# A change to a kernel

A Trainium2 kernel in raw Bass. Each change is traced through the code before it is run; then its result is given, and at the end why.

## The inputs

From the reference program:

~~~python
kernel_name = 'mk_adj_preln_d1_adj_r2_351932'
_drawn_inputs = setup_inputs
def setup_inputs(seed: int=0):
    np.random.seed(seed)
    _w = jnp.asarray
    def _rec_inputs():
        import jax
        import jax.numpy as jnp
        _gk = jax.random.key(seed)
        x = 0.0001732 + 1 * jax.random.normal(jax.random.fold_in(_gk, 1), (5120, 64), jnp.float32)
        _w = (1.0 + jnp.arange(5120, dtype=jnp.float32)) ** (-0.5)
        _w = _w / _w.mean()
        _pij = jnp.clip(0.00078125 * _w[:, None] * _w[None, :], 0.0, 1.0)
        _a = jax.random.uniform(jax.random.fold_in(_gk, 2), (5120, 5120)) < _pij
        _af = _a.astype(jnp.float32)
        _af = _af * jax.random.uniform(jax.random.fold_in(_gk, 3), (5120, 5120), jnp.float32, 0.05, 0.02)
        adj = _af
        return (x, adj)
    x, adj = _rec_inputs()
    def _L0_gnn_setup():
        import jax, jax.numpy as jnp
        import numpy as np
        N_USERS = 2048
        N_ITEMS = 3072
        EMB = 64
        LN_EPS = 1e-05
        key = jax.random.key(seed)
        ks = jax.random.split(key, 10)
        N = N_USERS + N_ITEMS
        ego = jax.random.normal(ks[0], (N, EMB), jnp.float32)
        adj = (jax.random.uniform(ks[1], (N, N), jnp.float32) < 0.01).astype(jnp.float32) * 0.02
        xav = float(np.sqrt(6.0 / (EMB + EMB)))
        W_u = jax.random.uniform(ks[2], (EMB, EMB), jnp.float32, -xav, xav)
        W_i = jax.random.uniform(ks[3], (EMB, EMB), jnp.float32, -xav, xav)
        diag_u = jax.random.uniform(ks[4], (N_USERS,), jnp.float32, 0.99, 1.01)
        diag_i = jax.random.uniform(ks[5], (N_ITEMS,), jnp.float32, 0.99, 1.01)
        par_u = jax.random.uniform(ks[6], (2,), jnp.float32, 0.0, 0.99)
        par_i = jax.random.uniform(ks[7], (2,), jnp.float32, 0.0, 0.99)
        ln_gamma = jnp.ones((EMB,), jnp.float32)
        ln_beta = jnp.zeros((EMB,), jnp.float32)
        return {'ego_embeddings': ego, 'adj': adj, 'W_u': W_u, 'diag_u': diag_u, 'par_u': par_u, 'W_i': W_i, 'diag_i': diag_i, 'par_i': par_i, 'ln_gamma': ln_gamma, 'ln_beta': ln_beta}
    _L0_gnn_all = _L0_gnn_setup()
    _L0_gnn_in = {k: v for k, v in _L0_gnn_all.items() if k in ('W_u', 'diag_u', 'par_u', 'W_i', 'diag_i', 'par_i', 'ln_gamma', 'ln_beta')}
    del _L0_gnn_all
    return {'x': x, 'adj': adj, 'L0_gnn_W_u': _L0_gnn_in['W_u'], 'L0_gnn_diag_u': _L0_gnn_in['diag_u'], 'L0_gnn_par_u': _L0_gnn_in['par_u'], 'L0_gnn_W_i': _L0_gnn_in['W_i'], 'L0_gnn_diag_i': _L0_gnn_in['diag_i'], 'L0_gnn_par_i': _L0_gnn_in['par_i'], 'L0_gnn_ln_gamma': _L0_gnn_in['ln_gamma'], 'L0_gnn_ln_beta': _L0_gnn_in['ln_beta']}
def setup_inputs(seed=0):
    import zlib
    import numpy as np
    out = dict(_drawn_inputs(seed))
    spreads = {'L0_gnn_ln_gamma': (1.0, 0.2), 'L0_gnn_ln_beta': (0.0, 0.1)}
    factors = {'L0_gnn_diag_u': 8.0, 'L0_gnn_W_i': 2.924, 'L0_gnn_diag_i': 8.0}
    for name, (base, spread) in spreads.items():
        noise = np.random.default_rng([zlib.crc32(name.encode()), seed]).standard_normal(out[name].shape)
        drawn = base * np.exp(spread * noise) if base else spread * noise
        out[name] = jnp.asarray(drawn.astype(out[name].dtype))
    for name, factor in factors.items():
        out[name] = (out[name] * factor).astype(out[name].dtype)
    return out
~~~

## The kernel

This version passes the check below. Lines that stand in the diff are not repeated here, as marked.

~~~python
from contextlib import ExitStack
# ... lines 2 to 22 stand in the diff
ACT = mybir.ActivationFunctionType
AX = mybir.AxisListType
def gnn_layer(nc, x, adj_rows, adj_cols, adj_last, w_u, w_i, diag, par_u, par_i, gamma, beta, out):
    ctx = ExitStack()
    with ctx:
        def sb(name, shape):
# ... lines 29 to 37 stand in the diff
        centre = sb("centre", [P, P])
        wdiag = sb("wdiag", [P, 2, P])
        diag_s = sb("diag_s", [P, TILES])
        par = sb("par", [P, 2, 2])
        gamma_s = sb("gamma_s", [P, D])
        beta_s = sb("beta_s", [P, D])
        eps = sb("eps", [P, 1])
        centred = sb("centred", [P, 2, GT, D])
        squares = sb("squares", [P, 2, GT, D])
        scaled = sb("scaled", [P, 2, GT, D])
        mean = sb("mean", [P, 2, GT])
        var = sb("var", [P, 2, GT])
# ... lines 50 to 67 stand in the diff
        s_centre_part = sem("s_centre_part")
        s_centre = sem("s_centre")
        s_sum = sem("s_sum")
        s_mean = sem("s_mean")
        s_centred = sem("s_centred")
        s_squares = sem("s_squares")
        s_var = sem("s_var")
        s_std = sem("s_std")
        s_rstd = sem("s_rstd")
        s_scale = sem("s_scale")
        s_h = sem("s_h")
        s_dh = sem("s_dh")
        s_dh_across = sem("s_dh_across")
        s_dh_copied = sem("s_dh_copied")
        s_dhw = sem("s_dhw")
        s_dhw_copied = sem("s_dhw_copied")
        s_dhw_back = sem("s_dhw_back")
        s_e = sem("s_e")
        s_res_part = sem("s_res_part")
        s_res = sem("s_res")
        s_first_done = sem("s_first_done")
# ... lines 89 to 96 stand in the diff
        s_o_gamma = sem("s_o_gamma")
        s_o_scaled = sem("s_o_scaled")
        s_o_done = sem("s_o_done")
        s_out = sem("s_out")
        def middle_steps(eng, step):
# ... lines 102 to 119 stand in the diff
            sp.dma_start(xs[:, 0:GT, :], x[:, 0:GT, :]).then_inc(s_x[0], 16)
            sp.dma_start(diag_s[:], diag).then_inc(s_diag, 16)
            for n, v in enumerate((par_u, par_i)):
# ... lines 123 to 149 stand in the diff
            sp.wait_ge(s_out, 16 * GROUPS)
        @block.gpsimd
        def _(pool):
            nc.gpsimd.memset(eps[:], LN_EPS).then_inc(s_eps, 1)
            nc.gpsimd.memset(ident[:], 0.0).then_inc(s_zero, 1)
            nc.gpsimd.memset(wdiag[:], 0.0).then_inc(s_zero, 1)
            nc.gpsimd.memset(zeros[:], 0.0).then_inc(s_zero, 1)
            nc.gpsimd.memset(centre[:], 0.0).then_inc(s_zero, 1)
            pool.wait_ge(s_zero, 4)
            nc.gpsimd.affine_select(out=ident[:], in_=ident[:], compare_op=ALU.not_equal, fill=1.0, base=0,
                                    pattern=[[-1, P]], channel_multiplier=1).then_inc(s_ident, 1)
            for m in range(GROUPS):
                if m == 0:
                    pool.wait_ge(s_scale, 2)
                if m >= 2:
                    pool.wait_ge(s_dh_across, m - 1)
                pool.wait_ge(s_h, m + 1)
                nc.gpsimd.tensor_tensor(scaled[:, m % 2], e[:, rows_of(m), :], by_tile(diag_s[:, rows_of(m)]),
                                        ALU.mult).then_inc(s_dh, 1)
                nc.gpsimd.tensor_tensor(xs[:, rows_of(m), :], xs[:, rows_of(m), :], e[:, rows_of(m), :],
                                        ALU.add).then_inc(s_res_part, 1)
            pool.wait_ge(s_vectors, 32)
            for m in range(GROUPS):
                pool.wait_ge(s_res_part, m + 1)
                nc.gpsimd.tensor_tensor(xs[:, rows_of(m), :], xs[:, rows_of(m), :],
                                        beta_s[:].unsqueeze(1).to_broadcast([P, GT, D]),
                                        ALU.add).then_inc(s_res, 1)
            pool.wait_ge(s_res, GROUPS)
            for d in range(2):
                half = slice(D * d, D * (d + 1))
                nc.gpsimd.memset(centre[half, half], -1.0 / D).then_inc(s_centre_part, 1)
# ... lines 181 to 190 stand in the diff
                    act.dma_start(wdiag[D * d:D * (d + 1), n, D * d:D * (d + 1)], w).then_inc(s_w, 16)
            act.dma_start(gamma_s[:], gamma.partition_broadcast(P)).then_inc(s_vectors, 16)
            act.dma_start(beta_s[:], beta.partition_broadcast(P)).then_inc(s_vectors, 16)
            def square(n):
                act.wait_ge(s_centred, n + 1)
                if n >= 2:
                    act.wait_ge(s_var, n - 1)
                nc.scalar.activation(squares[:, n % 2], centred[:, n % 2], ACT.Square).then_inc(s_squares, 1)
            def square_out(m):
                n = GROUPS + m
                act.wait_ge(s_o_centred, m + 1)
                act.wait_ge(s_var, n - 1)
                nc.scalar.activation(squares[:, n % 2], turn[:, m % 2].rearrange("p (k d) -> p k d", d=D),
                                     ACT.Square).then_inc(s_squares, 1)
            def std(n):
                act.wait_ge(s_var, n + 1)
                if n == 0:
                    act.wait_ge(s_eps, 1)
                nc.scalar.activation(var[:, n % 2], var[:, n % 2], ACT.Sqrt, bias=eps[:],
                                     scale=1.0 / D).then_inc(s_std, 1)
            def dh_across(m):
                act.wait_ge(s_dh_across, m + 1)
                if m >= 2:
                    act.wait_ge(s_dhw_back, m - 1)
                nc.scalar.copy(across[:, m % 2], h_acc[:, m]).then_inc(s_dh_copied, 1)
# ... lines 216 to 253 stand in the diff
                if m + 2 < GROUPS:
# ... lines 255 to 264 stand in the diff
                act.wait_ge(s_group_done, GROUPS * PANELS + m + 1)
                if m >= 2:
                    act.wait_ge(s_o_centred, m - 1)
                nc.scalar.copy(across[:, m % 2], h_acc[:, m]).then_inc(s_o_across, 1)
                square_out(m)
                std(GROUPS + m)
        @block.vector
        def _(dve):
            def centre_rows(n, source):
                nc.vector.tensor_reduce(mean[:, n % 2], source, AX.X, ALU.add).then_inc(s_sum, 1)
                dve.wait_ge(s_sum, n + 1)
                nc.vector.tensor_scalar(mean[:, n % 2], mean[:, n % 2], 1.0 / D, None, ALU.mult).then_inc(s_mean, 1)
                dve.wait_ge(s_mean, n + 1)
                nc.vector.tensor_tensor(centred[:, n % 2], source, by_tile(mean[:, n % 2]),
                                        ALU.subtract).then_inc(s_centred, 1)
            def sum_squares(n):
                dve.wait_ge(s_squares, n + 1)
                nc.vector.tensor_reduce(var[:, n % 2], squares[:, n % 2], AX.X, ALU.add).then_inc(s_var, 1)
            def inverse_deviation(n):
                dve.wait_ge(s_std, n + 1)
                nc.vector.reciprocal(rstd[:, n % 2], var[:, n % 2]).then_inc(s_rstd, 1)
                dve.wait_ge(s_rstd, n + 1)
                return by_tile(rstd[:, n % 2])
            def centre_x(m):
                dve.wait_ge(s_x[m], 16)
                centre_rows(m, xs[:, rows_of(m), :])
            def layer_input(m):
                sum_squares(m)
                r = inverse_deviation(m)
                nc.vector.scalar_tensor_tensor(e[:, rows_of(m), :], centred[:, m % 2], 0.0, r,
                                               ALU.max, ALU.mult).then_inc(s_h, 1)
            def embed(m):
                dve.wait_ge(s_dhw_back, m + 1)
# ... lines 298 to 320 stand in the diff
                nc.vector.tensor_scalar(diag_s[:, lo:hi], diag_s[:, lo:hi], par[:, n, 0:1], par[:, n, 1:2],
                                        ALU.mult, ALU.mult).then_inc(s_scale, 1)
            for m in range(1, GROUPS + 2):
                if m < GROUPS:
                    centre_x(m)
                if m <= GROUPS:
# ... lines 327 to 333 stand in the diff
            for m in range(GROUPS):
                n = GROUPS + m
                sum_squares(n)
                if m == 0:
                    dve.wait_ge(s_vectors, 32)
                nc.vector.tensor_tensor(scaled[:, m % 2], turn[:, m % 2].rearrange("p (k d) -> p k d", d=D),
                                        gamma_rows, ALU.mult).then_inc(s_o_gamma, 1)
                r = inverse_deviation(n)
                dve.wait_ge(s_o_gamma, m + 1)
                nc.vector.tensor_tensor(scaled[:, m % 2], scaled[:, m % 2], r, ALU.mult).then_inc(s_o_scaled, 1)
                dve.wait_ge(s_o_scaled, m + 1)
                dve.wait_ge(s_res, m + 1)
                res = xs[:, rows_of(m), :].rearrange("p (s b) d -> p b s d", s=2)
                nc.vector.tensor_tensor(res, scaled[:, m % 2].rearrange("p (b s) d -> p b s d", s=2), res,
                                        ALU.add).then_inc(s_o_done, 1)
# ... lines 349 to 356 stand in the diff
                                               scaled[:, m % 2, 2 * b:2 * b + 2, :].rearrange("p k d -> p (k d)"),
                                               ident[:])
                last.then_inc(s_dh_across, 1)
            def dh_weights(m):
                if m == 0:
                    pe.wait_ge(s_w, 64)
                pe.wait_ge(s_dh_copied, m + 1)
                nc.tensor.matmul(h_acc[:, m], wdiag[:, int(m >= USER_GROUPS)], across[:, m % 2],
                                 start=True, stop=True).then_inc(s_dhw, 1)
            def dhw_turn(m):
                pe.wait_ge(s_dhw_copied, m + 1)
                for b in range(BLOCKS):
                    last = nc.tensor.transpose(h_acc[:, m, P * b:P * (b + 1)],
                                               across[:, m % 2, P * b:P * (b + 1)], ident[:])
                last.then_inc(s_dhw_back, 1)
            def clear(m):
# ... lines 373 to 384 stand in the diff
                    last.then_inc(s_first_done, 1)
                return last
            def turn_block(rows, b):
# ... lines 388 to 425 stand in the diff
                for b in range(BLOCKS):
                    last = nc.tensor.transpose(t_acc[:, P * b:P * (b + 1)], t_across[:, P * b:P * (b + 1)], ident[:])
                    if isinstance(g, int) and g == 0 and b == 0:
                        last.then_inc(s_group_done, 1)
                last.then_inc(s_t_back, 1)
# ... lines 431 to 447 stand in the diff
                    pe.wait_ge(s_centre, 1)
                pe.wait_ge(s_o_across, m + 1)
                if m >= 2:
# ... lines 451 to 478 stand in the diff
            for m in range(GROUPS):
                second_waits(LAST, m)
                second(LAST, LAST % 2, m, (0, 1))
                if m >= 1:
                    out_turn(m - 1)
                second(LAST, LAST % 2, m, (2, 3)).then_inc(s_group_done, 1)
            out_turn(GROUPS - 1)
def kernel(x, adj, L0_gnn_W_u, L0_gnn_diag_u, L0_gnn_par_u, L0_gnn_W_i, L0_gnn_diag_i, L0_gnn_par_i,
           L0_gnn_ln_gamma, L0_gnn_ln_beta):
    import concourse.bacc as bacc
    import numpy as np
    from concourse.bass_utils import run_bass_kernel_spmd
# ... lines 491 to 507 stand in the diff
        "par_u": np.asarray(L0_gnn_par_u),
        "par_i": np.asarray(L0_gnn_par_i),
        "gamma": np.asarray(L0_gnn_ln_gamma),
        "beta": np.asarray(L0_gnn_ln_beta),
    }
    nc = bacc.Bacc("TRN2", target_bir_lowering=False, num_devices=1)
    ins = [nc.dram_tensor(name, a.shape, F32, kind="ExternalInput").ap() for name, a in arrays.items()]
    out = nc.dram_tensor("out", (P, TILES, D), F32, kind="ExternalOutput").ap()
    gnn_layer(nc, *ins, out)
    got = run_bass_kernel_spmd(nc, [arrays], core_ids=[0]).results[0]["out"]
    return np.ascontiguousarray(np.swapaxes(got, 0, 1)).reshape(N, D)
~~~

## The check

Each version is built for the chip and then run in the instruction-level simulator with its race detector on. The run must end, and the outputs must be finite and agree with the reference within bounds. A version can fail by a data race, a semaphore race, a deadlock, NaN or inf, wrong values, a read of memory that it has not written, or a refusal by the build. The simulator fills memory that was never written with NaN and refuses most reads of bytes that still belong to an earlier tile.

## Change 1, to the kernel above

~~~diff
--- before.py
+++ after.py
@@ -2,21 +2,26 @@
 import concourse.bass as bass
 from concourse import mybir
 P = 128
+Q = 32
 N = 5120
 D = 64
 N_USERS = 2048
 CHUNK = 512
+CHUNKS = N // CHUNK
 PANELS = N // CHUNK
+LAST = PANELS - 1
 BLOCKS = CHUNK // P
-GROUPS = N // (2 * CHUNK)
+GROUPS = CHUNKS // 2
 GT = 2 * BLOCKS
 TILES = N // P
 USER_GROUPS = N_USERS // (2 * CHUNK)
-TURNS = GROUPS * BLOCKS // 2
-LAST = PANELS - 1
-LAST_LOADED = (0, 1, 2, 3, 4)
-LAST_TURNED = [m for m in range(GROUPS) if m not in LAST_LOADED]
 LN_EPS = 1e-5
+TURNED = (0, 4, 8)
+SHIFTED = (2, 5, 6)
+LOADED = tuple(c for c in range(CHUNKS) if c not in TURNED + SHIFTED)
+STRAIGHT = tuple(sorted(SHIFTED + LOADED))
+TURNS = len(TURNED) * BLOCKS // 2
+assert max(TURNED) > max(SHIFTED)
 F32 = mybir.dt.float32
 BF16 = mybir.dt.bfloat16
 ALU = mybir.AluOpType
@@ -29,9 +34,9 @@
             return ctx.enter_context(nc.sbuf_tensor(name, shape, F32))
         def sem(name):
             return ctx.enter_context(nc.semaphore(name))
-        turned = sb("turned", [P, 2, GROUPS, BLOCKS, CHUNK])
-        direct = sb("direct", [P, GROUPS, BLOCKS, CHUNK])
-        cols = sb("cols", [P, GROUPS, BLOCKS, CHUNK])
+        turned = sb("turned", [P, 2, len(TURNED), BLOCKS, CHUNK])
+        direct = sb("direct", [P, len(STRAIGHT), BLOCKS, CHUNK])
+        cols = sb("cols", [P, len(STRAIGHT), BLOCKS, CHUNK])
         xs = sb("xs", [P, TILES, D])
         e = sb("e", [P, TILES, D])
         ident = sb("ident", [P, P])
@@ -50,18 +55,19 @@
         rstd = sb("rstd", [P, 2, GT])
         across = sb("across", [P, 2, CHUNK])
         t_across = sb("t_across", [P, CHUNK])
+        t_parts = sb("t_parts", [P, BLOCKS, 2, D])
         t = sb("t", [P, 2, BLOCKS, D])
         zeros = ctx.enter_context(nc.sbuf_tensor("zeros", [P, CHUNK], BF16))
         h_acc = ctx.enter_context(nc.psum_tensor("h_acc", [P, GROUPS, CHUNK], F32))
         t_acc = ctx.enter_context(nc.psum_tensor("t_acc", [P, CHUNK], F32))
         turn = ctx.enter_context(nc.psum_tensor("turn", [P, 2, CHUNK], F32))
+        s_x = [sem(f"s_x{m}") for m in range(GROUPS)]
         s_diag = sem("s_diag")
         s_vectors = sem("s_vectors")
         s_w = sem("s_w")
-        s_turned = [[sem(f"s_turned{a}{m}") for m in range(GROUPS)] for a in range(2)]
-        s_direct = [sem(f"s_direct{m}") for m in range(GROUPS)]
-        s_cols = [sem(f"s_cols{m}") for m in range(GROUPS)]
-        s_x = s_cols
+        s_turned = [[sem(f"s_turned{a}{i}") for i in range(len(TURNED))] for a in range(2)]
+        s_direct = [sem(f"s_direct{i}") for i in range(len(STRAIGHT))]
+        s_cols = [sem(f"s_cols{i}") for i in range(len(LOADED))]
         s_eps = sem("s_eps")
         s_zero = sem("s_zero")
         s_ident = sem("s_ident")
@@ -89,8 +95,11 @@
         s_group_done = sem("s_group_done")
         s_turn_full = [sem(f"s_turn_full{b}") for b in range(2)]
         s_turn_kept = [sem(f"s_turn_kept{b}") for b in range(2)]
+        s_shift_full = sem("s_shift_full")
+        s_shifted = sem("s_shifted")
         s_t_across = sem("s_t_across")
         s_t_back = sem("s_t_back")
+        s_t_parts = sem("s_t_parts")
         s_t = sem("s_t")
         s_o_across = sem("s_o_across")
         s_o_centred = sem("s_o_centred")
@@ -102,18 +111,30 @@
             with eng.Fori(0, PANELS // 2 - 1) as i:
                 step(2 * i + 1, 1, i)
                 step(2 * i + 2, 0, i + 1)
-        def turned_groups(g):
-            return LAST_TURNED if isinstance(g, int) and g == LAST else list(range(GROUPS))
-        def turns_before(g, m):
-            return TURNS * (g + 1) + BLOCKS // 2 * turned_groups(g).index(m)
-        def turns_before_0(m, chunk):
-            return BLOCKS * m + BLOCKS // 2 * chunk
+        def is_last(g):
+            return isinstance(g, int) and g == LAST
+        def turns(g, c):
+            return c in TURNED and not is_last(g)
+        def turns_before(g, c):
+            return TURNS * g + BLOCKS // 2 * TURNED.index(c)
+        def shifts_before(g, c):
+            return BLOCKS * (len(SHIFTED) * g + SHIFTED.index(c))
         def turned_loads(a, half):
             return half + 2 * a
+        def as_stored(a, c):
+            return turned[:, a, TURNED.index(c)] if c in TURNED else direct[:, STRAIGHT.index(c)]
+        def transposed(g, a, c, b):
+            if c in STRAIGHT:
+                return cols[:, STRAIGHT.index(c), b]
+            if is_last(g):
+                return turned[:, 0, TURNED.index(c), b]
+            return turned[:, a, TURNED.index(c), :, P * b:P * (b + 1)]
+        def bank(b):
+            return turn[:, b % 2].rearrange("p (k r) -> p k r", k=BLOCKS)
         def rows_of(m):
             return slice(GT * m, GT * (m + 1))
-        def by_tile(v, d=D):
-            return v.unsqueeze(2).to_broadcast([P, GT, d])
+        def by_tile(v):
+            return v.unsqueeze(2).to_broadcast([P, GT, D])
         block = ctx.enter_context(nc.Block())
         @block.sync
         def _(sp):
@@ -123,27 +144,33 @@
                 sp.dma_start(par[:, n, :], v.partition_broadcast(P)).then_inc(s_diag, 16)
             def load(where, what, signal):
                 sp.dma_start(where.rearrange("p b c -> p (b c)"), what).then_inc(signal, 16)
-            def load_cols(g, m):
-                load(cols[:, m], adj_cols[g - 1, m], s_cols[m])
+            def load_rows(g, a, c):
+                load(as_stored(a, c), adj_rows[g, c],
+                     s_turned[a][TURNED.index(c)] if c in TURNED else s_direct[STRAIGHT.index(c)])
+            def load_cols(g, c):
+                load(cols[:, STRAIGHT.index(c)], adj_cols[g, LOADED.index(c)], s_cols[LOADED.index(c)])
             def step(g, a):
                 for m in range(GROUPS):
                     sp.wait_ge(s_group_done, GROUPS * (g - 1) + m + 1)
-                    load(turned[:, a, m], adj_rows[g, m, 0], s_turned[a][m])
-                    load(direct[:, m], adj_rows[g, m, 1], s_direct[m])
-                    if not (isinstance(g, int) and g == 1):
-                        load_cols(g - 1, m)
-            for m in range(GROUPS):
-                load(turned[:, 1, m], adj_rows[0, m, 0], s_turned[1][m])
-                load(direct[:, m], adj_rows[0, m, 1], s_direct[m])
+                    for c in (2 * m, 2 * m + 1):
+                        if c in SHIFTED and not (isinstance(g, int) and g == 1):
+                            sp.wait_ge(s_shifted, shifts_before(g - 1, c) + BLOCKS)
+                        load_rows(g, a, c)
+                        if c in LOADED:
+                            load_cols(g - 1, c)
+            for c in range(CHUNKS):
+                load_rows(0, 1, c)
             step(1, 1)
             with sp.Fori(1, PANELS // 2) as i:
                 step(2 * i, 0)
                 step(2 * i + 1, 1)
             for m in range(GROUPS):
                 sp.wait_ge(s_group_done, GROUPS * LAST + m + 1)
-                if m in LAST_LOADED:
-                    load(turned[:, 0, m], adj_last[LAST_LOADED.index(m)], s_turned[0][m])
-                load_cols(LAST, m)
+                for c in (2 * m, 2 * m + 1):
+                    if c in TURNED:
+                        load(turned[:, 0, TURNED.index(c)], adj_last[TURNED.index(c)], s_turned[0][TURNED.index(c)])
+                    if c in LOADED:
+                        load_cols(LAST, c)
             for m in range(GROUPS):
                 sp.wait_ge(s_o_done, m + 1)
                 sp.dma_start(out[:, rows_of(m), :], xs[:, rows_of(m), :]).then_inc(s_out, 16)
@@ -181,10 +208,16 @@
             pool.wait_ge(s_centre_part, 2)
             nc.gpsimd.affine_select(out=centre[:], in_=centre[:], compare_op=ALU.not_equal, fill=1.0 - 1.0 / D,
                                     base=0, pattern=[[-1, P]], channel_multiplier=1).then_inc(s_centre, 1)
+            def add_t(g, a):
+                pool.wait_ge(s_t_parts, g + 1)
+                nc.gpsimd.tensor_tensor(t[:, a], t_parts[:, :, 0], t_parts[:, :, 1], ALU.add).then_inc(s_t, 1)
+            add_t(0, 0)
+            middle_steps(pool, lambda g, a, half: add_t(g, a))
+            add_t(LAST, LAST % 2)
         @block.scalar
         def _(act):
             for m in range(1, GROUPS):
-                act.dma_start(xs[:, GT * m:GT * (m + 1), :], x[:, GT * m:GT * (m + 1), :]).then_inc(s_x[m], 16)
+                act.dma_start(xs[:, rows_of(m), :], x[:, rows_of(m), :]).then_inc(s_x[m], 16)
             act.wait_ge(s_zero, 4)
             for n, w in enumerate((w_u, w_i)):
                 for d in range(2):
@@ -216,38 +249,41 @@
             def dhw_across(m):
                 act.wait_ge(s_dhw, m + 1)
                 nc.scalar.copy(across[:, m % 2], h_acc[:, m]).then_inc(s_dhw_copied, 1)
-            def keep_turn(g, a, m, b):
-                act.wait_ge(s_turn_full[b % 2], turns_before(g, m) + b // 2 + 1)
-                nc.scalar.copy(turned[:, a, m, :, P * b:P * (b + 1)],
-                               turn[:, b % 2].rearrange("p (k r) -> p k r", k=BLOCKS)
-                               ).then_inc(s_turn_kept[b % 2], 1)
+            def keep_turns(g, a, c, blocks):
+                for b in blocks:
+                    act.wait_ge(s_turn_full[b % 2], turns_before(g, c) + b // 2 + 1)
+                    nc.scalar.copy(transposed(g, a, c, b), bank(b)
+                                   ).then_inc(s_turn_kept[b % 2], 1)
             def keep_t_across(g):
                 act.wait_ge(s_first_done, g + 1)
                 nc.scalar.copy(t_across[:], t_acc[:]).then_inc(s_t_across, 1)
+            def keep_t_parts(g):
+                act.wait_ge(s_t_back, g + 1)
+                nc.scalar.copy(t_parts[:].rearrange("p b s d -> p (b s d)"), t_acc[:]).then_inc(s_t_parts, 1)
             def step(g, a, half):
                 for m in range(GROUPS):
+                    chunks = [c for c in (2 * m, 2 * m + 1) if turns(g, c)]
                     if m == GROUPS - 1:
                         keep_t_across(g)
-                    if m in turned_groups(g):
-                        for b in range(1, BLOCKS, 2):
-                            keep_turn(g, a, m, b)
-            def keep_turn_0(m, chunk, blocks):
-                for b in blocks:
-                    act.wait_ge(s_turn_full[b % 2], turns_before_0(m, chunk) + b // 2 + 1)
-                    where = (turned[:, 0, m, :, P * b:P * (b + 1)],
-                             cols[:, m, b].rearrange("p (k r) -> p k r", k=BLOCKS))[chunk]
-                    nc.scalar.copy(where, turn[:, b % 2].rearrange("p (k r) -> p k r", k=BLOCKS)
-                                   ).then_inc(s_turn_kept[b % 2], 1)
+                    for c in chunks:
+                        keep_turns(g, a, c, (0, 1))
+                    if m == GROUPS - 1:
+                        keep_t_parts(g)
+                    for c in chunks:
+                        keep_turns(g, a, c, (2, 3))
+            def keep_turns_0(m, blocks):
+                for c in (2 * m, 2 * m + 1):
+                    if c in TURNED:
+                        keep_turns(0, 0, c, blocks)
             square(0)
             square(1)
             std(0)
-            keep_turn_0(0, 0, range(2))
+            keep_turns_0(0, (0, 1))
             dh_across(0)
             square(2)
             std(1)
-            keep_turn_0(0, 0, range(2, BLOCKS))
+            keep_turns_0(0, (2, 3))
             dhw_across(0)
-            keep_turn_0(0, 1, range(BLOCKS))
             for m in range(GROUPS):
                 if m + 3 < GROUPS:
                     square(m + 3)
@@ -255,10 +291,11 @@
                     std(m + 2)
                 if m + 1 < GROUPS:
                     dh_across(m + 1)
-                    keep_turn_0(m + 1, 0, range(BLOCKS))
+                    keep_turns_0(m + 1, (0, 1))
                     dhw_across(m + 1)
-                    keep_turn_0(m + 1, 1, range(BLOCKS))
+                    keep_turns_0(m + 1, (2, 3))
             keep_t_across(0)
+            keep_t_parts(0)
             middle_steps(act, step)
             step(LAST, LAST % 2, LAST // 2)
             for m in range(GROUPS):
@@ -298,23 +335,27 @@
                 dve.wait_ge(s_res_part, m + 1)
                 nc.vector.tensor_tensor(e[:, rows_of(m), :], h_acc[:, m].rearrange("p (k d) -> p k d", d=D),
                                         e[:, rows_of(m), :], ALU.add).then_inc(s_e, 1)
-            def keep_turn(g, a, m, b):
-                dve.wait_ge(s_turn_full[0], turns_before(g, m) + b // 2 + 1)
-                nc.vector.tensor_copy(turned[:, a, m, :, P * b:P * (b + 1)],
-                                      turn[:, 0].rearrange("p (k r) -> p k r", k=BLOCKS)
-                                      ).then_inc(s_turn_kept[0], 1)
-            def keep_t(g, a):
-                dve.wait_ge(s_t_back, g + 1)
-                nc.vector.tensor_reduce(t[:, a], t_acc[:].rearrange("p (b s d) -> p b d s", b=BLOCKS, s=2),
-                                        AX.X, ALU.add).then_inc(s_t, 1)
+            def keep_shifts_0(m):
+                for c in (2 * m, 2 * m + 1):
+                    if c in SHIFTED:
+                        for b in range(BLOCKS):
+                            dve.wait_ge(s_shift_full, shifts_before(0, c) + b + 1)
+                            nc.vector.tensor_copy(
+                                transposed(0, 0, c, b).rearrange("p (k r) -> p k r", k=BLOCKS),
+                                bank(b)).then_inc(s_shifted, 1)
+            def shift(c):
+                for q in range(P // Q):
+                    rows = direct[Q * q:Q * (q + 1), STRAIGHT.index(c)].rearrange("p k (b r) -> p k b r", b=BLOCKS)
+                    for u in range(P // Q):
+                        where = cols[Q * u:Q * (u + 1), STRAIGHT.index(c)].rearrange("p b (k r) -> p k b r", k=BLOCKS)
+                        last = nc.vector.transpose(where[:, :, :, Q * q:Q * (q + 1)],
+                                                   rows[:, :, :, Q * u:Q * (u + 1)])
+                    last.then_inc(s_shifted, 1)
             def step(g, a, half):
-                for m in range(GROUPS):
-                    if m in turned_groups(g):
-                        keep_turn(g, a, m, 0)
-                    if m == GROUPS - 1:
-                        keep_t(g, a)
-                    if m in turned_groups(g):
-                        keep_turn(g, a, m, 2)
+                for c in SHIFTED:
+                    dve.wait_ge(s_group_done, GROUPS * g + c // 2 + 1)
+                    dve.wait_ge(s_direct[STRAIGHT.index(c)], 16 * (g + 1))
+                    shift(c)
             centre_x(0)
             dve.wait_ge(s_diag, 48)
             for n, (lo, hi) in enumerate(((0, N_USERS // P), (N_USERS // P, TILES))):
@@ -327,7 +368,7 @@
                     layer_input(m - 1)
                 if m >= 2:
                     embed(m - 2)
-            keep_t(0, 0)
+                    keep_shifts_0(m - 2)
             middle_steps(dve, step)
             step(LAST, LAST % 2, LAST // 2)
             gamma_rows = gamma_s[:].unsqueeze(1).to_broadcast([P, GT, D])
@@ -349,8 +390,6 @@
         @block.tensor
         def _(pe):
             def dh_turn(m):
-                if m == 0:
-                    pe.wait_ge(s_ident, 1)
                 pe.wait_ge(s_dh, m + 1)
                 for b in range(BLOCKS):
                     last = nc.tensor.transpose(h_acc[:, m, P * b:P * (b + 1)],
@@ -373,12 +412,16 @@
                 pe.wait_ge(s_e, m + 1)
                 nc.tensor.matmul(h_acc[:, m], zeros[:, 0:P], zeros[:], start=True, stop=False,
                                  skip_group_check=True)
-            def first(g, buffer, loads, m):
-                pe.wait_ge(s_turned[buffer][m], 16 * loads)
-                pe.wait_ge(s_direct[m], 16 * (g + 1))
+            def first(g, a, loads, m):
+                for c in (2 * m, 2 * m + 1):
+                    if c in TURNED:
+                        pe.wait_ge(s_turned[a][TURNED.index(c)], 16 * loads)
+                    else:
+                        pe.wait_ge(s_direct[STRAIGHT.index(c)], 16 * (g + 1))
                 for k in range(BLOCKS):
-                    for s, rows in enumerate((turned[:, buffer, m, k], direct[:, m, k])):
-                        last = nc.tensor.matmul(t_acc[D * s:D * (s + 1), :], e[:, GT * m + BLOCKS * s + k, :], rows,
+                    for s in range(2):
+                        last = nc.tensor.matmul(t_acc[D * s:D * (s + 1), :], e[:, GT * m + BLOCKS * s + k, :],
+                                                as_stored(a, 2 * m + s)[:, k],
                                                 start=(m == 0 and k == 0),
                                                 stop=(m == GROUPS - 1 and k == BLOCKS - 1))
                 if m == GROUPS - 1:
@@ -388,38 +431,51 @@
                 for k in range(BLOCKS):
                     last = nc.tensor.transpose(turn[:, b % 2, P * k:P * (k + 1)], rows[:, k, P * b:P * (b + 1)],
                                                ident[:])
-                last.then_inc(s_turn_full[b % 2], 1)
+                return last
             def turn_blocks(g, a, m, blocks):
-                for b in blocks:
-                    pe.wait_ge(s_turn_kept[b % 2], turns_before(g, m) + b // 2)
-                    turn_block(turned[:, a, m], b)
-            def turn_blocks_0(m, chunk, blocks):
-                if 0 in blocks:
-                    pe.wait_ge((s_turned[1][m], s_direct[m])[chunk], 16)
-                for b in blocks:
-                    before = turns_before_0(m, chunk) + b // 2
-                    if before:
-                        pe.wait_ge(s_turn_kept[b % 2], before)
-                    turn_block((turned[:, 1, m], direct[:, m])[chunk], b)
+                for c in (2 * m, 2 * m + 1):
+                    if turns(g, c):
+                        for b in blocks:
+                            pe.wait_ge(s_turn_kept[b % 2], turns_before(g, c) + b // 2)
+                            turn_block(as_stored(a, c), b).then_inc(s_turn_full[b % 2], 1)
+            turns_0 = [(c, b) for c in range(CHUNKS) if c not in LOADED for b in range(BLOCKS)]
+            def turn_blocks_0(m, blocks):
+                for c, b in turns_0:
+                    if c // 2 != m or b not in blocks:
+                        continue
+                    if b == 0:
+                        if c in TURNED:
+                            pe.wait_ge(s_turned[1][TURNED.index(c)], 16)
+                        else:
+                            pe.wait_ge(s_direct[STRAIGHT.index(c)], 16)
+                    n = turns_0.index((c, b))
+                    if n >= 2:
+                        c_before, b_before = turns_0[n - 2]
+                        if c_before in TURNED:
+                            pe.wait_ge(s_turn_kept[b % 2], turns_before(0, c_before) + b_before // 2 + 1)
+                        else:
+                            pe.wait_ge(s_shifted, shifts_before(0, c_before) + b_before + 1)
+                    turn_block(as_stored(1, c), b).then_inc(
+                        s_turn_full[b % 2] if c in TURNED else s_shift_full, 1)
             def second_waits(g, m):
-                pe.wait_ge(s_cols[m], 16 * (g + 1))
-                if m in turned_groups(g):
-                    for b in range(2):
-                        pe.wait_ge(s_turn_kept[b], turns_before(g, m) + 2)
-                else:
-                    pe.wait_ge(s_turned[0][m], 16 * (turned_loads(0, LAST // 2) + 1))
+                for c in (2 * m, 2 * m + 1):
+                    if c in LOADED:
+                        pe.wait_ge(s_cols[LOADED.index(c)], 16 * (g + 1))
+                    elif c in SHIFTED:
+                        pe.wait_ge(s_shifted, shifts_before(g, c) + BLOCKS)
+                    elif turns(g, c):
+                        for b in range(2):
+                            pe.wait_ge(s_turn_kept[b], turns_before(g, c) + BLOCKS // 2)
+                    else:
+                        pe.wait_ge(s_turned[0][TURNED.index(c)], 16 * (turned_loads(0, LAST // 2) + 1))
                 if m == 0:
                     pe.wait_ge(s_t, g + 1)
             def second(g, a, m, blocks):
                 for b in blocks:
-                    if m in turned_groups(g):
-                        chunk0 = turned[:, a, m, :, P * b:P * (b + 1)]
-                    else:
-                        chunk0 = turned[:, 0, m, b]
-                    for s, rows in enumerate((chunk0, cols[:, m, b])):
-                        last = nc.tensor.matmul(h_acc[D * s:D * (s + 1), m], t[:, a, b, :], rows, start=False,
-                                                stop=(isinstance(g, int) and g == LAST and b == BLOCKS - 1),
-                                                skip_group_check=True)
+                    for s in range(2):
+                        last = nc.tensor.matmul(h_acc[D * s:D * (s + 1), m], t[:, a, b, :],
+                                                transposed(g, a, 2 * m + s, b), start=False,
+                                                stop=(is_last(g) and b == BLOCKS - 1), skip_group_check=True)
                 return last
             def t_turn(g):
                 pe.wait_ge(s_t_across, g + 1)
@@ -431,17 +487,14 @@
             def step(g, a, half):
                 for m in range(GROUPS):
                     if m == 0:
-                        pe.wait_ge(s_t, g)
+                        pe.wait_ge(s_t_parts, g)
                     first(g, a, turned_loads(a, half), m)
-                    turns = m in turned_groups(g)
-                    if turns:
-                        turn_blocks(g, a, m, (0, 1))
+                    turn_blocks(g, a, m, (0, 1))
                     second_waits(g - 1, m)
                     second(g - 1, 1 - a, m, (0, 1))
                     if m == GROUPS - 1:
                         t_turn(g)
-                    if turns:
-                        turn_blocks(g, a, m, (2, 3))
+                    turn_blocks(g, a, m, (2, 3))
                     second(g - 1, 1 - a, m, (2, 3)).then_inc(s_group_done, 1)
             def out_turn(m):
                 if m == 0:
@@ -451,28 +504,26 @@
                     pe.wait_ge(s_squares, GROUPS + m - 1)
                     pe.wait_ge(s_o_gamma, m - 1)
                 else:
-                    pe.wait_ge(s_turn_kept[m], TURNS * PANELS + BLOCKS // 2 * len(LAST_TURNED))
+                    pe.wait_ge(s_turn_kept[m], TURNS * LAST)
                 for b in range(BLOCKS):
                     last = nc.tensor.matmul(turn[:, m % 2, P * b:P * (b + 1)],
                                             across[:, m % 2, P * b:P * (b + 1)], centre[:], start=True, stop=True)
                 last.then_inc(s_o_centred, 1)
             pe.wait_ge(s_ident, 1)
-            turn_blocks_0(0, 0, range(2))
+            turn_blocks_0(0, (0, 1))
             dh_turn(0)
-            turn_blocks_0(0, 0, range(2, BLOCKS))
+            turn_blocks_0(0, (2, 3))
             dh_weights(0)
             dhw_turn(0)
-            turn_blocks_0(0, 1, range(BLOCKS))
             for m in range(GROUPS):
                 clear(m)
                 last = first(0, 1, 1, m)
                 if m + 1 < GROUPS:
                     last.then_inc(s_group_done, 1)
                     dh_turn(m + 1)
-                    turn_blocks_0(m + 1, 0, range(BLOCKS))
                     dh_weights(m + 1)
                     dhw_turn(m + 1)
-                    turn_blocks_0(m + 1, 1, range(BLOCKS))
+                    turn_blocks_0(m + 1, range(BLOCKS))
             t_turn(0)
             middle_steps(pe, step)
             step(LAST, LAST % 2, LAST // 2)
@@ -491,17 +542,16 @@
     def tiles(v):
         v = np.asarray(v)
         return np.ascontiguousarray(np.swapaxes(v.reshape(TILES, P, *v.shape[1:]), 0, 1))
-    by_rows = np.asarray(adj).reshape(GROUPS, 2, BLOCKS, P, PANELS, CHUNK)
-    by_cols = np.asarray(adj).reshape(GROUPS, 2, CHUNK, PANELS, BLOCKS, P)[:, 1, :, 1:]
-    last_by_cols = np.asarray(adj).reshape(GROUPS, 2, CHUNK, PANELS, BLOCKS, P)[:, 0, :, LAST]
+    by_rows = np.asarray(adj).reshape(CHUNKS, BLOCKS, P, PANELS, CHUNK)
+    by_cols = np.asarray(adj).reshape(CHUNKS, CHUNK, PANELS, BLOCKS, P)
     arrays = {
         "x": tiles(x),
-        "adj_rows": np.ascontiguousarray(by_rows.transpose(4, 0, 1, 3, 2, 5)).reshape(
-            PANELS, GROUPS, 2, P, BLOCKS * CHUNK),
-        "adj_cols": np.ascontiguousarray(by_cols.transpose(2, 0, 4, 3, 1)).reshape(
-            PANELS - 1, GROUPS, P, BLOCKS * CHUNK),
-        "adj_last": np.ascontiguousarray(last_by_cols[list(LAST_LOADED)].transpose(0, 3, 2, 1)).reshape(
-            len(LAST_LOADED), P, BLOCKS * CHUNK),
+        "adj_rows": np.ascontiguousarray(by_rows.transpose(3, 0, 2, 1, 4)).reshape(
+            PANELS, CHUNKS, P, BLOCKS * CHUNK),
+        "adj_cols": np.ascontiguousarray(by_cols[list(LOADED)].transpose(2, 0, 4, 3, 1)).reshape(
+            PANELS, len(LOADED), P, BLOCKS * CHUNK),
+        "adj_last": np.ascontiguousarray(by_cols[list(TURNED), :, LAST].transpose(0, 3, 2, 1)).reshape(
+            len(TURNED), P, BLOCKS * CHUNK),
         "w_u": np.asarray(L0_gnn_W_u),
         "w_i": np.asarray(L0_gnn_W_i),
         "diag": tiles(np.concatenate([np.asarray(L0_gnn_diag_u), np.asarray(L0_gnn_diag_i)])),
~~~

### Trace

1. Hunks, in order.
   - Constants: chunks 0, 4, 8 are TURNED; 2, 5, 6 SHIFTED; 1, 3, 7, 9 LOADED. `TURNS` becomes 6.
   - Buffers: `turned` has 3 chunks per side, `direct` and `cols` 7 each; `t_parts` is new.
   - Semaphores: `s_x` gets its own list, `s_turned`, `s_direct` and `s_cols` are re-indexed, and `s_shift_full`, `s_shifted`, `s_t_parts` are new.
   - Helpers: `turns_before`, `shifts_before`, `as_stored`, `transposed`, `bank`.
   - Sync: loads go by chunk, with an `s_shifted` wait for shifted chunks.
   - Pool: `add_t` writes `t` and increments `s_t`.
   - Scalar: `keep_turns`, `keep_t_parts`, a new step, and a new start-up order.
   - Vector: `keep_shifts_0` and `shift` replace `keep_turn` and `keep_t`.
   - Tensor: waits by chunk, new `turn_blocks_0`, and a new start-up order.
   - Host: layouts of `adj_rows`, `adj_cols`, `adj_last`.

2. Space. `turned` is 2·3·8192 = 49152 bytes per partition; `direct` and `cols` are 57344 each. They sum to 163840, as before (81920 + 40960 + 40960). Then come `xs` and `e` 20480, `ident`, `centre` and `wdiag` 2048, small vectors 692, `centred`, `squares` and `scaled` 12288, `mean`, `var` and `rstd` 192, `across` 4096, `t_across` 2048, `t` 2048, `zeros` 1024, and `t_parts` 2048. The total is 210804. The Trainium skill's SBUF page gives about 208 KiB usable, 212992 bytes. About 2.1 KB stays free, more than rounding the few small tensors would take.

3. Is `shift` legal and right? Input `direct[32q:32q+32]` viewed as k, b, r and cut to 32 columns at 32u holds A[512c+128k+32q+p', 512g+128b+32u+r']. The output is partition 32u+r', block b, column 128k+32q+p'. That is what `transposed` must hold at `cols[:, i, b]`. Each block is 32×32 SBUF to SBUF, the form the Vector engine's transpose supports. Each chunk gives four increments, one per q, which equals `BLOCKS`.

4. Are start-up bank reuses counted correctly? `turns_0` lists chunks 0, 2, 4, 5, 6, 8 with four blocks each, so entry n−2 is the preceding user of the same `turn` bank. For (4, 0) this is (2, 2), and the wait is `s_shifted >= 0 + 2 + 1 = 3`. Vector's third copy of chunk 2 supplies it. For (8, 0) it is (6, 2), with wait 8 + 2 + 1 = 11. Those counts agree with `keep_shifts_0`.

5. Dropped `if m == 0: pe.wait_ge(s_ident, 1)` in `dh_turn`: the tensor queue already runs `pe.wait_ge(s_ident, 1)` before `turn_blocks_0(0, (0, 1))`, and waits on one sequencer hold what follows.

6. Start-up order at group 0. Tensor: blocks 0 and 1 of chunk 0, `dh_turn(0)`, blocks 2 and 3, `dh_weights(0)`, `dhw_turn(0)`. Scalar: `keep_turns_0(0, (0, 1))`, `dh_across(0)`, `square(2)`, `std(1)`, `keep_turns_0(0, (2, 3))`, `dhw_across(0)`. The first keep wants `s_turn_full[0] >= 1`, supplied before `dh_turn(0)`. The second wants 2, supplied before `dh_weights(0)`. Chunk 0 therefore leaves both `s_turn_full` semaphores at 2, and `dhw_across(0)` sees `s_dhw = 1`. Group 0 runs through.

7. Start-up order at group 1 (loop trip m = 0). Tensor: `clear(0)`, `first(0, ...)`, `dh_turn(1)`, `dh_weights(1)`, `dhw_turn(1)`, then `turn_blocks_0(1, range(BLOCKS))`. Scalar: `square(3)`, `std(2)`, `dh_across(1)`, `keep_turns_0(1, (0, 1))`, `dhw_across(1)`. Chunks 2 and 3 are not in TURNED, so both keeps of this trip are empty. `dhw_across(1)` gives `s_dhw_copied = 2` and `dhw_turn(1)` passes. Chunk 2 is then transposed, with Vector draining it after `embed(1)`, whose wait `s_dhw_back >= 2` precedes those transposes. No cycle here.

8. Start-up order at group 2 (trip m = 1). Chunk 4 is in TURNED, so the keeps are no longer empty. Scalar runs
   `dh_across(2)`, `keep_turns_0(2, (0, 1))`, `dhw_across(2)`, `keep_turns_0(2, (2, 3))`.
   The first keep executes `act.wait_ge(s_turn_full[b % 2], turns_before(g, c) + b // 2 + 1)` with `turns_before(0, 4) = 6·0 + 2·1 = 2`, so it needs `s_turn_full[0] >= 3`. The value left by chunk 0 is 2. Chunk 2's blocks increment `s_shift_full` instead.

9. Who raises it to 3? Only `turn_blocks_0(2, range(BLOCKS))`, at (4, 0). On the tensor queue that call follows `dh_turn(2)`, `dh_weights(2)` and `dhw_turn(2)`. The diff removed the call that stood between `dh_turn(m + 1)` and `dh_weights(m + 1)`, while Scalar kept a keep in the matching slot ahead of `dhw_across(m + 1)`.

10. Can tensor get past `dhw_turn(2)`? It starts with `pe.wait_ge(s_dhw_copied, m + 1)`, that is 3. The sole increment of `s_dhw_copied` is in `dhw_across`, and the third one is queued on Scalar behind the keep of step 8. Tensor waits for Scalar's `dhw_across(2)`; Scalar waits for tensor's (4, 0) transposes. Neither wait precedes the other's supply, and no other engine increments either semaphore. The cycle is closed on every schedule. The tensor engine's pull-ahead is for weight loads only, so a later transpose cannot complete past the queued wait.

11. Remaining places. `t` moves to Pool: `t_parts[:, :, 0]` plus `t_parts[:, :, 1]` is SBUF only, which respects Pool's lack of PSUM access. `keep_t_parts` waits `s_t_back >= g + 1`, and `pe.wait_ge(s_t_parts, g)` guards the next write of `t_acc`. The next `t_parts` copy follows a `t_turn`, which follows `second_waits(g - 1, 0)` with `s_t >= g`, so Pool has finished reading. In a steady step, `keep_t_across` precedes the (0, 1) keeps of group 4 on Scalar, and tensor signals `s_first_done` before its turns there; no second cycle shows. On the host, `adj_cols` has `PANELS` panels and is indexed by g from 0, consistent with `load_cols(g - 1, c)`.

12. Weighing. Space, the block transposes, the bank counts and the `t` hand-over hold up. The start-up order does not: at group 2 Scalar stands at `s_turn_full[0] >= 3` and tensor at `s_dhw_copied >= 3`, each supplied only behind the other's wait. Vector, Pool and Sync then run dry behind them. The forecast is a deadlock during start-up, before any output is stored.

Verdict before the run: it deadlocks (chance of passing: 3 in 100).

### Result

The version deadlocked.

~~~text
DeadlockException: Deadlock detected!
simulate(): machine quiescent with 21 timeline(s) still parked — deadlock:
  core 0 I-1092: parked on SemWait { wait: SyncWait { sync_type: semaphore, id: 143, ant_name: Some("s_dhw_copied"), wait_mode: sem_ge_imm, wait_value: Some(3), wait_reg: None }, receive_overhead_ns: 29 }
  core 0 I-365: parked on SemWait { wait: SyncWait { sync_type: semaphore, id: 138, ant_name: Some("s_h"), wait_mode: sem_ge_imm, wait_value: Some(5), wait_reg: None }, receive_overhead_ns: 35 }
  core 0 I-461: parked on SemWait { wait: SyncWait { sync_type: semaphore, id: 150, ant_name: Some("s_turn_full0"), wait_mode: sem_ge_imm, wait_value: Some(3), wait_reg: None }, receive_overhead_ns: 8 }
[cut]
~~~

## Trying a fix

Step 10 found this cycle. The message's I-1092 waits for `s_dhw_copied` 3 and I-461 for `s_turn_full0` 3, both exactly as counted there. The repair queues `dhw_across(m + 1)` before the keeps, which matches the tensor order; splitting tensor's turns instead would put (5, 0) before (4, 2).

~~~diff
--- before.py
+++ after.py
@@ -292,6 +292,6 @@
                 if m + 1 < GROUPS:
                     dh_across(m + 1)
+                    dhw_across(m + 1)
                     keep_turns_0(m + 1, (0, 1))
-                    dhw_across(m + 1)
                     keep_turns_0(m + 1, (2, 3))
             keep_t_across(0)
~~~

`dhw_across(2)` now supplies `s_dhw_copied` 3 before any keep, so `dhw_turn(2)` passes and chunk 4's turns feed the keeps. The same holds for chunk 8 in group 4. Vector can run `embed(2)` before it drains chunk 5, and `s_shifted` reaches 11 before (8, 0). No count or buffer changes. The main risk is a fault in the steady steps that the deadlock hid, such as the four-dimensional `nc.vector.transpose` views; the recounted waits there agree. Chance of passing: 85 in 100.

The patched version passed the check.

The run confirms that the start-up order was the only fault this check could find; the patched version was not run on a chip. It cures the fault and keeps every part of the change. The forecast's "before any keep" holds within a trip only, as it does in chunk 8's trip: chunk 0's keeps run earlier than `dhw_across(2)`. No other place needs mending.

## Why change 1 failed

The deciding rule comes from the code: two queues deadlock when each stands at a wait whose only supply is queued behind the other's wait. The Trainium skill's page on debugging hangs lists unsatisfiable semaphore waits as a cause, so a chip would hang too (not run).

Before the change, tensor's `turn_blocks_0(m + 1, 0, range(BLOCKS))` stood between `dh_turn(m + 1)` and `dh_weights(m + 1)`, so Scalar's keep ahead of `dhw_across(m + 1)` was always supplied.

The trace in hindsight. Steps 8 to 10 decided the case, and their waits, counts and conclusion hold. One sentence of step 10 is worded the wrong way round: "Neither wait precedes the other's supply". In the queues each wait does stand ahead of the other's supply, and that is what closes the cycle. Recounted: the space total of 210804 bytes, `turns_before(0, 4)` = 2, and the start-up bank waits of 3 and 11.

The result also bears out step 7: group 1 passed, since tensor is parked at 3 and not at 2. The message's `s_h` at 5 is Pool's wait for group 4, a follower: Vector stops in `embed(2)` before it reaches `layer_input(4)`.

The patched version differs from the failing one only in Scalar's order. Its pass therefore settles, for this check, the points that steps 2 to 5 and 11 cleared, the block transposes and the steady steps among them. The verdict did not rest on left-out lines.

To carry over. When a change moves work past a handshake on one engine's queue, line up the partner engine's queue against it, and run the trips in which the partner's wait for the moved work is not empty. Here the first was group 2: in group 1 tensor's moved call already turned chunk 2, but Scalar's keeps were empty.
